# Moving the expert split from five pairs to six, with the last pair's routing, table building and result loading rescheduled

A Trainium2 kernel in raw Bass, reviewed for correctness before it was run.

## The reference

~~~python
import numpy as np
import jax
import jax.numpy as jnp
def _softmax(x, axis=-1):
    return jax.nn.softmax(x, axis=axis)
def _gelu(x):
    return jax.nn.gelu(x, approximate=True)
def _silu(x):
    return jax.nn.silu(x)
def _sigmoid(x):
    return jax.nn.sigmoid(x)
def _layernorm(x, axis=-1, eps=1e-05):
    m = jnp.mean(x, axis=axis, keepdims=True)
    v = jnp.var(x, axis=axis, keepdims=True)
    return (x - m) / jnp.sqrt(v + eps)
def _scatter_add(tgt, idx, src, axis=0):
    return tgt.at[idx].add(src)
def _segment_sum(src, seg, n):
    return jax.ops.segment_sum(src, seg, n)
kernel_name = 'mk_conv_attn_hybrid_d2_conv_nchw512_r4_95f944'
def setup_inputs(seed: int=0):
    np.random.seed(seed)
    _w = jnp.asarray
    def _rec_inputs():
        import jax
        import jax.numpy as jnp
        _gk = jax.random.key(seed)
        x = -0.000125 + 0.9999 * jax.random.normal(jax.random.fold_in(_gk, 1), (16, 128, 16, 16), jnp.float32)
        return x
    x = _rec_inputs()
    def _L0_conv_setup():
        import jax, jax.numpy as jnp
        import numpy as np
        B, C, H, W, K = (16, 128, 16, 16, 7)
        LN_EPS = 1e-05
        key = jax.random.key(seed)
        ks = jax.random.split(key, 6)
        x = jax.random.normal(ks[0], (B, C, H, W), dtype=jnp.float32)
        K_w = jax.random.normal(ks[1], (K * K, C), dtype=jnp.float32) * 0.02
        K_b = jnp.zeros((K * K,), dtype=jnp.float32)
        conv0_w = jax.random.normal(ks[2], (C, C), dtype=jnp.float32) * 0.02
        conv0_b = jnp.zeros((C,), dtype=jnp.float32)
        ln_w = jnp.ones((C, K, K), dtype=jnp.float32)
        ln_b = jnp.zeros((C, K, K), dtype=jnp.float32)
        conv1_w = jax.random.normal(ks[3], (C, C), dtype=jnp.float32) * 0.02
        conv1_b = jnp.zeros((C,), dtype=jnp.float32)
        return {'x': x, 'K_w': K_w, 'K_b': K_b, 'conv0_w': conv0_w, 'conv0_b': conv0_b, 'ln_w': ln_w, 'ln_b': ln_b, 'conv1_w': conv1_w, 'conv1_b': conv1_b}
    _L0_conv_all = _L0_conv_setup()
    _L0_conv_in = {k: v for k, v in _L0_conv_all.items() if k in ('K_w', 'K_b', 'conv0_w', 'conv0_b', 'ln_w', 'ln_b', 'conv1_w', 'conv1_b')}
    del _L0_conv_all
    def _L1_attn_setup():
        import jax, jax.numpy as jnp
        import numpy as np
        key = jax.random.key(seed)
        x = jax.random.normal(key, (8, 512, 128), dtype=jnp.float32)
        return {'x': x}
    _L1_attn_all = _L1_attn_setup()
    _L1_attn_in = {k: v for k, v in _L1_attn_all.items() if k in ()}
    del _L1_attn_all
    def _L1_ffn_setup():
        import jax, jax.numpy as jnp
        import numpy as np
        B, S, D = (4, 512, 128)
        E, H, K = (8, 256, 2)
        def _moe_forward(x, router_w, router_b, w1, b1, wg, bg, wv, bv, w2, b2):
            b, s, d = x.shape
            xf = x.reshape(-1, d)
            T = xf.shape[0]
            scores = xf @ router_w + router_b
            probs = jax.nn.softmax(scores, axis=-1)
            topk_p, topk_i = jax.lax.top_k(probs, K)
            gates = jnp.zeros((T, E), xf.dtype).at[jnp.arange(T)[:, None], topk_i].set(topk_p)
            h = jnp.einsum('td,edh->teh', xf, w1) + b1[None]
            gated = jax.nn.silu(jnp.einsum('teh,ehf->tef', h, wg) + bg[None]) * (jnp.einsum('teh,ehf->tef', h, wv) + bv[None])
            y = jnp.einsum('tef,efd->ted', gated, w2) + b2[None]
            out = jnp.einsum('ted,te->td', y, gates)
            return out.reshape(b, s, d)
        key = jax.random.key(seed)
        ks = jax.random.split(key, 8)
        s_in = 0.02
        return {'x': jax.random.normal(ks[0], (B, S, D), jnp.float32), 'router_w': jax.random.normal(ks[1], (D, E), jnp.float32) * s_in, 'router_b': jnp.zeros((E,), jnp.float32), 'w1': jax.random.normal(ks[2], (E, D, H), jnp.float32) * s_in, 'b1': jnp.zeros((E, H), jnp.float32), 'wg': jax.random.normal(ks[3], (E, H, H), jnp.float32) * s_in, 'bg': jnp.zeros((E, H), jnp.float32), 'wv': jax.random.normal(ks[4], (E, H, H), jnp.float32) * s_in, 'bv': jnp.zeros((E, H), jnp.float32), 'w2': jax.random.normal(ks[5], (E, H, D), jnp.float32) * s_in, 'b2': jnp.zeros((E, D), jnp.float32)}
    _L1_ffn_all = _L1_ffn_setup()
    _L1_ffn_in = {k: v for k, v in _L1_ffn_all.items() if k in ('router_w', 'router_b', 'w1', 'b1', 'wg', 'bg', 'wv', 'bv', 'w2', 'b2')}
    del _L1_ffn_all
    return {'x': x, 'L0_conv_K_w': _L0_conv_in['K_w'], 'L0_conv_K_b': _L0_conv_in['K_b'], 'L0_conv_conv0_w': _L0_conv_in['conv0_w'], 'L0_conv_conv0_b': _L0_conv_in['conv0_b'], 'L0_conv_ln_w': _L0_conv_in['ln_w'], 'L0_conv_ln_b': _L0_conv_in['ln_b'], 'L0_conv_conv1_w': _L0_conv_in['conv1_w'], 'L0_conv_conv1_b': _L0_conv_in['conv1_b'], 'L1_ffn_router_w': _L1_ffn_in['router_w'], 'L1_ffn_router_b': _L1_ffn_in['router_b'], 'L1_ffn_w1': _L1_ffn_in['w1'], 'L1_ffn_b1': _L1_ffn_in['b1'], 'L1_ffn_wg': _L1_ffn_in['wg'], 'L1_ffn_bg': _L1_ffn_in['bg'], 'L1_ffn_wv': _L1_ffn_in['wv'], 'L1_ffn_bv': _L1_ffn_in['bv'], 'L1_ffn_w2': _L1_ffn_in['w2'], 'L1_ffn_b2': _L1_ffn_in['b2']}
def reference(x, L0_conv_K_w, L0_conv_K_b, L0_conv_conv0_w, L0_conv_conv0_b, L0_conv_ln_w, L0_conv_ln_b, L0_conv_conv1_w, L0_conv_conv1_b, L1_ffn_router_w, L1_ffn_router_b, L1_ffn_w1, L1_ffn_b1, L1_ffn_wg, L1_ffn_bg, L1_ffn_wv, L1_ffn_bv, L1_ffn_w2, L1_ffn_b2):
    import jax
    import jax.numpy as jnp
    def _L0_conv_ref(x, K_w, K_b, conv0_w, conv0_b, ln_w, ln_b, conv1_w, conv1_b):
        import jax, jax.numpy as jnp
        import numpy as np
        B, C, H, W, K = (16, 128, 16, 16, 7)
        LN_EPS = 1e-05
        b, c, h, w = x.shape
        kk = K_w.shape[0]
        k = int(round(kk ** 0.5))
        hw = h * w
        query = x.reshape(b, c, hw)
        key = jnp.einsum('bchw,oc->bohw', x, K_w) + K_b[None, :, None, None]
        key = key.reshape(b, kk, hw).transpose(0, 2, 1)
        key = jax.nn.softmax(key, axis=1)
        filters = jnp.einsum('bcn,bnk->bck', query, key).reshape(b, c, k, k)
        filters = jnp.einsum('bcij,oc->boij', filters, conv0_w) + conv0_b[None, :, None, None]
        mean = jnp.mean(filters, axis=(1, 2, 3), keepdims=True)
        var = jnp.var(filters, axis=(1, 2, 3), keepdims=True)
        filters = (filters - mean) * jax.lax.rsqrt(var + LN_EPS)
        filters = filters * ln_w[None] + ln_b[None]
        filters = jax.nn.relu(filters)
        filters = jnp.einsum('bcij,oc->boij', filters, conv1_w) + conv1_b[None, :, None, None]
        wgt = filters.reshape(b * c, 1, k, k)
        x_r = x.reshape(1, b * c, h, w)
        pad = k // 2
        out = jax.lax.conv_general_dilated(x_r, wgt, window_strides=(1, 1), padding=[(pad, pad), (pad, pad)], feature_group_count=b * c, dimension_numbers=('NCHW', 'OIHW', 'NCHW'))
        return out.reshape(b, c, h, w)
    def _L1_attn_ref(x):
        import jax, jax.numpy as jnp
        import numpy as np
        q = jnp.tanh(x)
        scale = 1.0 / jnp.sqrt(jnp.asarray(x.shape[-1], dtype=x.dtype))
        scores = jnp.einsum('bsd,btd->bst', q, q) * scale
        a = jax.nn.softmax(scores, axis=-1)
        return jnp.einsum('bst,btd->bsd', a, x)
    def _L1_ffn_ref(x, router_w, router_b, w1, b1, wg, bg, wv, bv, w2, b2):
        import jax, jax.numpy as jnp
        import numpy as np
        B, S, D = (4, 512, 128)
        E, H, K = (8, 256, 2)
        def _moe_forward(x, router_w, router_b, w1, b1, wg, bg, wv, bv, w2, b2):
            b, s, d = x.shape
            xf = x.reshape(-1, d)
            T = xf.shape[0]
            scores = xf @ router_w + router_b
            probs = jax.nn.softmax(scores, axis=-1)
            topk_p, topk_i = jax.lax.top_k(probs, K)
            gates = jnp.zeros((T, E), xf.dtype).at[jnp.arange(T)[:, None], topk_i].set(topk_p)
            h = jnp.einsum('td,edh->teh', xf, w1) + b1[None]
            gated = jax.nn.silu(jnp.einsum('teh,ehf->tef', h, wg) + bg[None]) * (jnp.einsum('teh,ehf->tef', h, wv) + bv[None])
            y = jnp.einsum('tef,efd->ted', gated, w2) + b2[None]
            out = jnp.einsum('ted,te->td', y, gates)
            return out.reshape(b, s, d)
        return _moe_forward(x, router_w, router_b, w1, b1, wg, bg, wv, bv, w2, b2)
    def _gn(v, G=32, eps=1e-05):
        B_, C_, H_, W_ = v.shape
        g = v.reshape(B_, G, C_ // G, H_, W_)
        m = jnp.mean(g, axis=(2, 3, 4), keepdims=True)
        s = jnp.var(g, axis=(2, 3, 4), keepdims=True)
        return ((g - m) / jnp.sqrt(s + eps)).reshape(v.shape)
    def _ln_c(v, eps=1e-06):
        m = jnp.mean(v, axis=1, keepdims=True)
        s = jnp.var(v, axis=1, keepdims=True)
        return (v - m) / jnp.sqrt(s + eps)
    def _ln_t(v, eps=1e-05):
        m = jnp.mean(v, axis=-1, keepdims=True)
        s = jnp.var(v, axis=-1, keepdims=True)
        return (v - m) / jnp.sqrt(s + eps)
    def _to_tokens(v):
        B_, C_, H_, W_ = v.shape
        return v.reshape(B_, C_, H_ * W_).transpose(0, 2, 1)
    def _from_tokens(t, like):
        B_, C_, H_, W_ = like.shape
        return t.transpose(0, 2, 1).reshape(B_, C_, H_, W_)
    x = x + _L0_conv_ref(_gn(x), L0_conv_K_w, L0_conv_K_b, L0_conv_conv0_w, L0_conv_conv0_b, L0_conv_ln_w, L0_conv_ln_b, L0_conv_conv1_w, L0_conv_conv1_b)
    t = _to_tokens(x)
    t = t + _L1_attn_ref(_ln_t(t))
    t = t + _L1_ffn_ref(_ln_t(t), L1_ffn_router_w, L1_ffn_router_b, L1_ffn_w1, L1_ffn_b1, L1_ffn_wg, L1_ffn_bg, L1_ffn_wv, L1_ffn_bv, L1_ffn_w2, L1_ffn_b2)
    x = _from_tokens(t, x)
    return x
_drawn_inputs = setup_inputs
def setup_inputs(seed=0):
    import zlib
    import numpy as np
    out = dict(_drawn_inputs(seed))
    spreads = {'L0_conv_K_b': (0.0, 2.0),
     'L0_conv_conv0_b': (0.0, 0.1),
     'L0_conv_ln_w': (1.0, 0.2),
     'L0_conv_ln_b': (0.0, 0.1),
     'L0_conv_conv1_b': (0.0, 0.1),
     'L1_ffn_router_b': (0.0, 0.8),
     'L1_ffn_b1': (0.0, 0.8),
     'L1_ffn_bg': (0.0, 0.8),
     'L1_ffn_bv': (0.0, 0.8),
     'L1_ffn_b2': (0.0, 2.0)}
    factors = {'L1_ffn_router_w': 5.451,
     'L1_ffn_w1': 8.0,
     'L1_ffn_wg': 8.0,
     'L1_ffn_wv': 8.0,
     'L1_ffn_w2': 8.0}
    for name, (base, spread) in spreads.items():
        noise = np.random.default_rng([zlib.crc32(name.encode()), seed]).standard_normal(out[name].shape)
        drawn = base * np.exp(spread * noise) if base else spread * noise
        out[name] = jnp.asarray(drawn.astype(out[name].dtype))
    for name, factor in factors.items():
        out[name] = (out[name] * factor).astype(out[name].dtype)
    return out
~~~

## The kernel before

This version passed the check below.

Parts that the change does not touch are left out, as marked.

~~~python
from contextlib import ExitStack
import numpy as np
import concourse.bass as bass
from concourse import mybir
F32 = mybir.dt.float32
BF16 = mybir.dt.bfloat16
F32R = mybir.dt.float32r
U32 = mybir.dt.uint32
I32 = mybir.dt.int32
ALU = mybir.AluOpType
ACT = mybir.ActivationFunctionType
AX = mybir.AxisListType
P = 128
BATCH, C, SIDE_IN, TAPS = 16, 128, 16, 7
HW = SIDE_IN * SIDE_IN
KK = TAPS * TAPS
KKP = 64
GROUP = C // 32
PAIRS = BATCH // 2
CHUNKS = HW // P
TILES = 2 * CHUNKS
PAIR_TOKENS = 2 * HW
TOKENS = BATCH * HW
EXPERTS, HID = 8, 256
EPS = 1e-5
PAD = TAPS // 2
SIDE = SIDE_IN + PAD
FREQS = (SIDE * SIDE + 1) // 2
WIDE = 121
REST = FREQS - WIDE
IM_ROW = 64
BOTH = IM_ROW + REST
REGION = TOKENS + P
ROWS = EXPERTS * REGION + P
ROW = C + 4
SPLIT = 5
FULL = 2 * SPLIT * PAIR_TOKENS // P - (EXPERTS - 1)
EARLY = 2 * SPLIT * PAIR_TOKENS // P + EXPERTS - 1
BLOCKS = 2 * TOKENS // P + EXPERTS - 1
UPTO = (SPLIT, PAIRS)
RING = 14
SKIP = 1 << 20
def constants():
    k = np.arange(P)
    ident = np.eye(P)
    group = (k[:, None] // GROUP == k[None, :] // GROUP) / GROUP
    mean = np.full((P, P), 1.0 / (C * KK))
    before = (k[:, None] < k[None, :]).astype(np.float64)
    freq = [(0, 0)] + [(u, v) for u in range(SIDE) for v in range(SIDE)
                       if (u, v) < ((-u) % SIDE, (-v) % SIDE)]
    u, v = np.array(freq).T
    pos = np.arange(HW)
    angle = 2 * np.pi / SIDE * (np.outer(pos // SIDE_IN, u) + np.outer(pos % SIDE_IN, v))
    tap = np.arange(KK)
    shift = 2 * np.pi / SIDE * (np.outer(PAD - tap // TAPS, u) + np.outer(PAD - tap % TAPS, v))
    weight = np.where(np.arange(FREQS) == 0, 1.0, 2.0) / SIDE ** 2
    def both(top, bottom):
        gap = np.zeros((top.shape[0], IM_ROW - REST))
        return np.concatenate([top[:, WIDE:], gap, bottom[:, WIDE:]], 1)
    re, im = np.cos(angle), -np.sin(angle)
    fwd = np.concatenate([re[:, :WIDE], im[:, :WIDE], both(re, im)], 1)
# ... lines 62 to 71 left out
WIDTHS = {"ident": P, "group": P, "mean": P, "before": P, "fwd": CHUNKS * (2 * WIDE + BOTH),
          "tapf": 2 * WIDE + 2 * BOTH, "inv": 4 * HW}
STARTS = dict(zip(WIDTHS, np.cumsum([0] + list(WIDTHS.values())).tolist()))
CONST_COLS = sum(WIDTHS.values())
# ... lines 76 to 80 left out
def build(nc, a_in, out):
    ctx = ExitStack()
    def sb(name, shape, dt=F32):
        return ctx.enter_context(nc.sbuf_tensor(name, shape, dt))
    def sem(name):
        return ctx.enter_context(nc.semaphore(name))
    with ctx:
        rows_dram = nc.dram_tensor("rows_dram", (ROWS, ROW), F32, kind="Internal").ap()
        moe_dram = nc.dram_tensor("moe_dram", (2 * TOKENS, C), F32, kind="Internal").ap()
# ... lines 90 to 190 left out
        banks = [ctx.enter_context(nc.psum_tensor(f"bank{i}", [P, 512], F32)) for i in range(8)]
# ... lines 192 to 238 left out
        STAGES = 7
        rounds = PAIRS + STAGES - 3
        LAST = PAIRS - 1
        experts = expert_programs(sb, sem, out, dict(
            rows_dram=rows_dram, moe_dram=moe_dram, ident=ident, ident_mean=const[:, 0:2 * P], iota8=iota8, base=base,
            b2_all=b2_all, w_high=w_high, w_low=w_low, w2_all=w2_all, t2=t2, first=xt, banks=banks, sent=sent, ld_w2=ld_w2, ld_b2=ld_b2,
# ... lines 245 to 250 left out
        N, A, B, D, E = 0, 1, 2, 4, 5
        CC = 3
# ... lines 253 to 260 left out
        with nc.Block() as block:
            @block.sync
            def _(sp):
# ... lines 264 to 300 left out
                sp.dma_start(b2_all[:, :], a_in["b2"].rearrange("e c -> (e c)").partition_broadcast(P)).then_inc(ld_b2, 16)
                experts["sync"](sp)
            @block.gpsimd
            def _(pool):
# ... lines 305 to 313 left out
                pool.wait_ge(iota_ready, 4)
                experts["constants"](pool)
                def dispatch(f, tiles):
                    for t in tiles:
                        for k in range(2):
                            pool.indirect_dma_start(
                                rows_dram, bass.IndirectOffsetOnAxis(ap=slot[:, f % 2, 2 * t + k:2 * t + k + 1], axis=0),
                                row[:, f % 2, t, k, :], None).then_inc(sent[f % 2], 16)
                for i in range(rounds):
                    n, a, b, c, d, e, f = stages(i)
                    if f is not None:
# ... lines 325 to 342 left out
                    if d is not None:
                        pool.wait_ge(ln2_var_done, d + 1)
                        after(pool, z2_done, d)
                        pool.tensor_tensor(ln2_rstd[:, :], ln2_var[:, :], minus_half[:, :], ALU.pow).then_inc(ln2_rstd_done, 1)
                dispatch(LAST - 1, range(1, TILES))
                def last_dispatch(t):
                    pool.wait_ge(row_done, PAIRS)
                    pool.wait_ge(row2_done, PAIRS)
                    dispatch(LAST, range(t, t + 1))
                experts["gpsimd"](pool, last_dispatch)
            @block.scalar
            def _(act):
# ... lines 355 to 366 left out
                def weights_exp(e):
                    act.wait_ge(lshift_done, e + 1)
                    after(act, row_done, e)
                    act.activation(lexp[:, :, :].rearrange("p t e -> p (t e)"),
                                   lshift[:, :, :].rearrange("p t e -> p (t e)"), ACT.Exp).then_inc(lexp_done, 1)
                for i in range(rounds):
                    n, a, b, c, d, e, _ = stages(i)
                    x = expert_in(i)
# ... lines 375 to 446 left out
                    if n is not None:
# ... lines 448 to 453 left out
                        last.then_inc(g_done, 1)
                experts["scalar"](act, lambda: router_input(LAST), lambda: second_row(LAST), lambda: weights_exp(LAST))
            @block.vector
            def _(dve):
# ... lines 458 to 511 left out
                def logits_of(e):
                    source = bank_t if e == LAST else bank_b
                    dve.wait_ge(logit_psum, e + 1)
                    dve.tensor_copy(logits[:, :, :].rearrange("p t e -> p (t e)"), source[:, 0:TILES * EXPERTS]).then_inc(logits_done, 1)
# ... lines 516 to 541 left out
                    dve.reciprocal(lrec[:, :], lsum[:, :]).then_inc(route_step, 1)
                def weights_of(e):
                    dve.wait_ge(route_step, 7 * e + 5)
                    dve.tensor_tensor(row[:, e % 2, :, :, C], lexp[:, :, 0:2], spread(lrec[:, :], 2, 2), ALU.mult)
                def positions_of(e):
                    source = bank_t if e == LAST else bank_b
                    dve.wait_ge(rank_psum, e + 1)
                    after(dve, base_done, e)
                    dve.tensor_tensor(base[:, e + 1, :], base[:, e, :], source[:, 96:96 + EXPERTS], ALU.add).then_inc(base_done, 1)
                    dve.tensor_tensor(pos[:, :, :], source[:, 64:96].rearrange("p (t e) -> p t e", t=TILES),
                                      spread(base[:, e, :], 1, TILES), ALU.add).then_inc(pos_done, 1)
                def chosen_positions_of(e):
                    dve.wait_ge(pos_done, e + 1)
                    for k in range(2):
                        last = dve.tensor_tensor(posk[:, :, k, :], chosen[:, :, k, :], pos[:, :, :], ALU.mult)
                    last.then_inc(route_step, 1)
                def slots_of(e):
                    dve.wait_ge(route_step, 7 * e + 6)
                    dve.reduce_sum(slotf[:, :], posk[:, :, :, :].rearrange("p t k e -> p (t k) e"), AX.X).then_inc(route_step, 1)
                def slot_indices_of(e):
                    dve.wait_ge(route_step, 7 * e + 7)
                    dve.tensor_copy(slot[:, e % 2, :], slotf[:, :]).then_inc(row_done, 1)
                def last_pair(j):
                    if j == 2:
                        rows_of(LAST)
                    if j == 7:
                        logits_of(LAST)
                    if j == 8:
                        best_of(LAST)
                    if j == 9:
                        best_index_of(LAST)
                    if j == 10:
                        chosen_of(LAST)
                    if j == 11:
                        either_of(LAST)
                    if j == 12:
                        exp_sum_of(LAST)
                    if j == 13:
                        exp_reciprocal_of(LAST)
                    if j == 14:
                        weights_of(LAST)
                    if j == 14:
                        positions_of(LAST)
                    if j == 15:
                        chosen_positions_of(LAST)
                    if j == 16:
                        slots_of(LAST)
                    if j == 17:
                        slot_indices_of(LAST)
                    if j == 3:
                        experts["second_table"](dve, 0)
                    if 18 <= j <= 21:
                        experts["second_table"](dve, j - 17)
                    if j == 25:
                        experts["table"](dve, 1)
                for i in range(rounds):
                    n, a, b, c, d, e, _ = stages(i)
                    x = expert_in(i)
                    if i == 1:
                        dve.wait_ge(ld_c1, 32)
                        dve.tensor_copy(before[:, :], cst("before")).then_inc(const_ready, 1)
                        dve.wait_ge(ld_router, 32)
                        dve.tensor_tensor(router_d[:, :], router_w, router_0[:, :], ALU.subtract).then_inc(router_sub, 1)
                        dve.wait_ge(router_sub, 1)
                        dve.tensor_copy(router_d[0:1, :], router_b[:, :]).then_inc(router_done, 1)
                        experts["triangle"](dve)
                    if b is not None:
                        dve.wait_ge(fmean_psum, b + 1)
                        after(dve, fsqs_done, b)
                        dve.tensor_tensor(fcen[:, :, :], f0[:, :, :], spread(bank_b[:, 128:130], 2, KK), ALU.subtract).then_inc(fcen_done, 1)
                    if a is not None:
                        dve.wait_ge(keys_done, a + 1)
                        dve.reduce_max(kmax[:, :], bank_k[:, 0:HW], AX.X).then_inc(key_step, 1)
                    if e is not None:
                        rows_of(e)
                        if e == LAST - 1:
                            experts["table"](dve, 0)
                    if a is not None:
                        dve.wait_ge(key_step, 2 * a + 1)
                        dve.tensor_tensor(ksum_b[:, :], kmax[:, :], key_b, ALU.add).then_inc(key_step, 1)
                        dve.wait_ge(key_step, 2 * a + 2)
                        after(dve, kexp_done, a)
                        dve.tensor_tensor(kshift[:, :], key_b, ksum_b[:, :], ALU.subtract).then_inc(kshift_done, 1)
                    if x is not None and b is None and a is not None:
                        weight_bias(x)
                    if c is not None:
                        products(c)
                    if b is not None:
                        dve.wait_ge(fcen_done, b + 1)
                        dve.tensor_tensor(flw[:, :, :], fcen[:, :, :], spread(ln_w, 1, 2), ALU.mult).then_inc(flw_done, 1)
                    if c is not None:
                        spectrum(c)
                    if a is not None:
                        dve.wait_ge(kexp_done, a + 1)
                        dve.reciprocal(krec[:, :], ktot[:, :]).then_inc(krec_done, 1)
                    if c is not None:
                        rest_products(c)
                    if n is not None:
                        dve.wait_ge(ld_x[n % 2], 16 * (n // 2 + 1))
                        for s in range(2):
                            last = dve.bn_stats(gn_raw[:, n % 2, s, :], xc[:, n % 2, s * HW:(s + 1) * HW])
                        last.then_inc(gn_step, 1)
                    if e is not None:
                        if e == 0:
                            dve.wait_ge(iota_ready, 4)
                        logits_of(e)
                    if e is not None:
                        best_of(e)
                        best_index_of(e)
                    if n is not None:
                        dve.wait_ge(gn_step, 3 * n + 1)
                        for s in range(2):
                            last = dve.bn_aggr(gn_mv[:, n % 2, s, :], gn_raw[:, n % 2, s, :])
                        last.then_inc(gn_mv_done, 1)
                    if e is not None:
                        chosen_of(e)
                    if b is not None:
                        dve.wait_ge(fvar_psum, b + 1)
                        dve.tensor_scalar(fvar[:, :], bank_b[:, 132:134], EPS, None, ALU.add).then_inc(fvar_done, 1)
                    if e is not None:
                        either_of(e)
                        exp_sum_of(e)
                    if x is not None and a is not None:
                        if b is not None:
                            weight_bias(x)
                        low_part(x)
                    if n is not None:
                        dve.wait_ge(gn_avg, n + 1)
                        dve.tensor_tensor(gn_dev[:, :], gn_mv[:, n % 2, :, 0], bank_d1[:, 0:2], ALU.subtract).then_inc(gn_step, 1)
                        dve.tensor_copy(gn_mean[:, n % 2, :], bank_d1[:, 0:2])
                        dve.wait_ge(gn_step, 3 * n + 2)
                        dve.tensor_tensor(gn_sq[:, :], gn_dev[:, :], gn_dev[:, :], ALU.mult).then_inc(gn_step, 1)
                    if e is not None:
                        exp_reciprocal_of(e)
                    if n is not None:
                        dve.wait_ge(gn_step, 3 * n + 3)
                        dve.tensor_tensor(gn_e2[:, :], gn_sq[:, :], gn_mv[:, n % 2, :, 1], ALU.add).then_inc(gn_e2_done, 1)
                    if b is not None:
                        dve.wait_ge(frstd_done, b + 1)
                        dve.wait_ge(flw_done, b + 1)
                        for s in range(2):
                            last = dve.scalar_tensor_tensor(fln[:, s, :], flw[:, s, :], frstd[:, s:s + 1], ln_b, ALU.mult, ALU.add)
                        last.then_inc(fln_done, 1)
                    if e is not None:
                        weights_of(e)
                    if b is not None:
                        dve.wait_ge(fln_done, b + 1)
                        dve.tensor_scalar(frelu[:, :, :], fln[:, :, :], 0.0, None, ALU.max).then_inc(frelu_done, 1)
# ... lines 690 to 731 left out
                    if d is not None:
                        dve.wait_ge(arec_done, d + 1)
                        dve.wait_ge(attn_psum, d + 1)
                        for t in range(TILES):
                            h, s = divmod(t, 2)
                            last = dve.scalar_tensor_tensor(t2[:, d, t, :], bank_o[:, t * C:(t + 1) * C], arec[:, s, h:h + 1],
                                                            t1[:, d % 2, t, :], ALU.mult, ALU.add)
                        last.then_inc(t2_done, 1)
                        dve.wait_ge(t2_done, d + 1)
                        layer_norm_stats(t2[:, d], ln2_raw, ln2_mv, ln2_var, ln2_step, ln2_var_done, d)
                    if e == SPLIT - 1:
                        experts["first_table"](dve)
                    if x is not None and a is None:
                        weight_bias(x)
# ... lines 746 to 749 left out
                    if expert_in(i + 1) is not None:
                        weight_differences(expert_in(i + 1))
                experts["vector"](dve, last_pair)
            @block.tensor
            def _(pe):
# ... lines 755 to 765 left out
                def router_input(i, e):
                    after(pe, gt_done, through(i, A))
                    after(pe, qt_done, through(i, D))
                    if e >= PAIRS - 3 and e < LAST:
                        keep_busy(bank_t[:, 0:2 * P], 1)
                    pe.wait_ge(z2_done, e + 1)
# ... lines 772 to 774 left out
                def router(i, e):
                    bank = bank_t if e == LAST else bank_b
                    if e == 0:
                        pe.wait_ge(router_done, 1)
                    after(pe, fcen_done, through(i, B))
                    after(pe, filt_done, through(i - 1, B))
                    after(pe, pos_done, e)
                    if e >= PAIRS - 3 and e < LAST:
                        keep_busy(bank[:, 2 * P:4 * P], 2)
                    pe.wait_ge(z2t_done, e + 1)
# ... lines 785 to 787 left out
                def ranks(i, e):
                    bank = bank_t if e == LAST else bank_b
                    if e == 0:
                        pe.wait_ge(const_ready, 1)
# ... lines 792 to 809 left out
                def features_of_z(i, d):
                    after(pe, gt_done, through(i, A))
                    after(pe, z2t_done, through(i - 1, E))
                    after(pe, qt_done, d)
                    if d == LAST:
                        keep_busy(bank_t[:, 0:2 * P], 3)
                    pe.wait_ge(z_done, d + 1)
                    for t in range(TILES):
                        h, s = divmod(t, 2)
                        last = pe.transpose(bank_t[:, s * HW + h * P:s * HW + (h + 1) * P], z[:, d % 2, t, :], ident)
                    last.then_inc(zt_psum, 1)
# ... lines 821 to 827 left out
                for i in range(rounds):
# ... lines 829 to 906 left out
                        pe.matmul(bank_b[:, 132:134], mean_all, fsqs[:, :], start=True, stop=True).then_inc(fvar_psum, 1)
                    if x is not None and b is not None and a is not None:
                        expert_weights(i, x)
                    if a is not None:
                        if a == 0:
                            keep_busy(bank_o[:, 0:2 * P], 5)
                        pe.wait_ge(kprob_done, a + 1)
                        for h in range(CHUNKS):
                            last = pe.transpose(bank_k[:, HW + h * P:HW + (h + 1) * P], kprob[:, h * P:(h + 1) * P], ident)
                        last.then_inc(pt_psum, 1)
                    if n is not None:
                        pe.wait_ge(gn_mv_done, n + 1)
                        after(pe, zhat_done, 2 * through(i, CC))
                        pe.matmul(bank_d1[:, 0:2], group_avg, gn_mv[:, n % 2, :, 0], start=True, stop=True).then_inc(gn_avg, 1)
                    if c is not None:
                        pe.wait_ge(zhat_done, 2 * (c + 1))
                        after(pe, t2_done, through(i - 1, D))
                        after(pe, t1_done, c)
                        for h in range(CHUNKS):
                            for r in range(4):
                                last = pe.matmul(bank_o[:, h * 2 * C:(h + 1) * 2 * C], inv[0:tile_rows[r], r, h * P:(h + 1) * P],
                                                 zhat[0:tile_rows[r], r, :], start=(r == 0), stop=(r == 3))
                        last.then_inc(conv_psum, 1)
                    if d is not None and c is None:
                        attention(i, d)
                    if e is not None:
                        ranks(i, e)
                    if n is not None:
                        if c is None:
                            keep_busy(bank_o[:, 0:2 * P], (0, 1, 5)[i])
                        pe.wait_ge(gn_e2_done, n + 1)
                        pe.matmul(bank_d1[:, 4:6], group_avg, gn_e2[:, :], start=True, stop=True).then_inc(gn_avg2, 1)
                    if a is not None:
                        pe.wait_ge(pt_done, a + 1)
                        pe.wait_ge(gt_done, a + 1)
                        for s in range(2):
                            for h in range(CHUNKS):
                                last = pe.matmul(bank_k[:, s * KKP:(s + 1) * KKP], gt[:, a % 2, h, s * C:(s + 1) * C],
                                                 pt[:, h, s * KKP:(s + 1) * KKP], start=(h == 0), stop=(h == CHUNKS - 1))
                        last.then_inc(fraw_psum, 1)
                    if d is not None and c is not None:
                        attention(i, d)
                    if b is not None:
                        pe.wait_ge(frelu_done, b + 1)
                        after(pe, pos_done, through(i, E))
                        for s in range(2):
                            last = pe.matmul(bank_b[0:KK, 256 + s * C:256 + (s + 1) * C], frelu[:, s, :], c1_t, start=True, stop=True)
                        last.then_inc(filt_psum, 1)
                    if x is not None and a is None:
                        expert_weights(i, x)
                    if i == 0:
                        pe.wait_ge(ld_bias, 32)
                        pe.transpose(bank_b[0:EXPERTS * 4, 0:P], bgv[:, :], ident).then_inc(bgt_psum, 1)
                    if i == 1:
                        pe.wait_ge(bgt_done, 1)
                    if i == rounds - 2:
                        experts["table_columns"](pe, 0)
                def last_pair(j):
                    if j == 4:
                        router_input(rounds, LAST)
                    if j == 6:
                        router(rounds, LAST)
                    if j == 13:
                        ranks(rounds, LAST)
                    if j == 23:
                        experts["table_columns"](pe, 1)
                experts["tensor"](pe, last_pair)
def expert_programs(sb, sem, out, g):
    rows_dram, moe_dram, ident, banks = g["rows_dram"], g["moe_dram"], g["ident"], g["banks"]
    ident_mean = g["ident_mean"]
    iota8, base, w_high, w_low, w2_all, t2, y_first = g["iota8"], g["base"], g["w_high"], g["w_low"], g["w2_all"], g["t2"], g["first"]
    b2_all = g["b2_all"]
    E, NB, U = EXPERTS, BLOCKS, RING
    A = FULL
    NTHR = TOKENS // P
    ZERO = EXPERTS * REGION
    region = sb("region", [P, 2, E])
    threshold = sb("threshold", [P, NTHR])
    channel = sb("channel", [P, 1])
    channel_rows = sb("channel_rows", [P, 1])
    iota17 = sb("iota17", [P, 2 * E + 1])
    last_row = sb("last_row", [P, NTHR])
    count = sb("count", [P, E])
    more = sb("more", [P, E, NTHR])
    nblk = sb("nblk", [P, 2 * E])
    begun = sb("begun", [P, 2 * E])
    ceiling = sb("ceiling", [P, E])
    room = sb("room", [P, E])
    cumt = sb("cumt", [P, 2 * E, 2 * E])
    upto = sb("upto", [P, 2 * E, 2 * E])
# ... lines 997 to 1006 left out
    block_expert = sb("block_expert", [P, 1])
    table = sb("table", [1, 2, 2, P], I32)
    pad_at = sb("pad_at", [1, E], I32)
    pad_row = sb("pad_row", [P, ROW])
# ... lines 1011 to 1027 left out
    S = {n: sem("moe_" + n) for n in names}
    xs_loaded = [sem(f"moe_xs_loaded{u}") for u in range(U)]
    ys_sent = [sem(f"moe_ys_sent{u}") for u in range(U)]
    y_loaded = [sem(f"moe_y_loaded{p}") for p in range(PAIRS)]
    def half_of(j):
        return int(j >= A)
    def entry(j):
        return j - A * half_of(j)
    def constants_(pool):
        pool.memset(pad_row[:, :], 0.0)
        pool.iota(region[:, :, :], pattern=[[0, 2], [REGION, E]], base=0, channel_multiplier=0, allow_small_or_imprecise_dtypes=True)
        pool.iota(threshold[:, :], pattern=[[P, NTHR]], base=0, channel_multiplier=0, allow_small_or_imprecise_dtypes=True)
        pool.iota(last_row[:, :], pattern=[[P, NTHR]], base=P - 1, channel_multiplier=0, allow_small_or_imprecise_dtypes=True)
        pool.iota(channel[:, :], pattern=[[0, 1]], base=0, channel_multiplier=1, allow_small_or_imprecise_dtypes=True)
        pool.iota(channel_rows[:, :], pattern=[[0, 1]], base=0, channel_multiplier=P, allow_small_or_imprecise_dtypes=True)
        pool.iota(iota17[:, :], pattern=[[1, 2 * E + 1]], base=0, channel_multiplier=0, allow_small_or_imprecise_dtypes=True)
        pool.iota(offset[:, 2 * E:], pattern=[[0, 1]], base=ZERO, channel_multiplier=-P,
                  allow_small_or_imprecise_dtypes=True).then_inc(S["consts"], 1)
        pool.wait_ge(S["consts"], 1)
        pool.iota(pad_row[:, C + 1:C + 2].bitcast(U32), pattern=[[0, 1]], base=SKIP, channel_multiplier=1).then_inc(S["consts"], 1)
        pool.wait_ge(S["consts"], 2)
        pool.dma_start(rows_dram[ZERO:ZERO + P, :], pad_row[:, :]).then_inc(S["zeros_sent"], 16)
    def gpsimd(pool, last_dispatch):
        for j in range(NB):
            u = j % U
            pool.wait_ge(S["ys_done"], j + 1)
            pool.indirect_dma_start(moe_dram, bass.IndirectOffsetOnAxis(ap=xs[:, u, C + 1:C + 2].bitcast(U32), axis=0),
                                    ys[:, u, :], None, bounds_check=2 * TOKENS - 1, oob_is_err=False).then_inc(ys_sent[u], 16)
            t, k = divmod(j - 18, 2)
            if 0 <= t < TILES and k == 0:
                last_dispatch(t)
    def load_result(queue, p, k):
        halves = moe_dram.rearrange("(k n p t) c -> k n p (t c)", k=2, n=P, t=TILES)
        into = y_second[p] if k else y_first[:, p, :, :]
        queue.dma_start(into.rearrange("n t c -> n (t c)"), halves[k, :, p]).then_inc(y_loaded[p], 16)
    def all_sent(queue, count):
        for u in range(U):
            queue.wait_ge(ys_sent[u], 16 * len(range(u, count, U)))
    def store(queue, p):
        queue.wait_ge(S["sum_done"], p + 1)
        queue.dma_start(out[:, p], y_second[p]).then_inc(S["stored"], 16)
    def sync(sp):
        def write_pads():
            sp.wait_ge(S["pad_at_ready"], 1)
            sp.wait_ge(S["consts"], 2)
            for e in range(E):
                row0 = sp.value_load(pad_at[0:1, e:e + 1], min_val=0, max_val=ZERO)
                sp.dma_start(rows_dram[bass.ds(row0, P), :], pad_row[:, :]).then_inc(S["pads_sent"], 16)
        def rows_ready(k):
            if k == 1:
                write_pads()
            sp.wait_ge(S["table_ready"], k + 1)
            if k == 1:
                sp.wait_ge(S["zeros_sent"], 16)
                sp.wait_ge(S["pads_sent"], 16 * E)
            for s in range(2):
                sp.wait_ge(g["sent"][s], 16 * 2 * TILES * len(range(s, UPTO[k], 2)))
        for j in range(NB):
            u = j % U
            if entry(j) == 0:
                rows_ready(half_of(j))
            if j >= U:
                sp.wait_ge(ys_sent[u], 16 * (j // U))
            row0 = sp.value_load(table[0:1, half_of(j), 0, entry(j):entry(j) + 1], min_val=0, max_val=ZERO)
            sp.dma_start(xs[:, u, :], rows_dram[bass.ds(row0, P), :]).then_inc(xs_loaded[u], 16)
            p = j - (EARLY + U - 1)
            if p == 0:
                all_sent(sp, EARLY)
            if 0 <= p < SPLIT:
                load_result(sp, p, 0)
                load_result(sp, p, 1)
        for p in range(SPLIT):
            store(sp, p)
        all_sent(sp, NB)
        for p in range(SPLIT, PAIRS):
            load_result(sp, p, 0)
        for p in range(SPLIT, PAIRS):
            store(sp, p)
        sp.wait_ge(S["stored"], 16 * PAIRS)
    def scalar(act, transposed_rows, second_row, weights_exp):
        def high_part(j):
            act.wait_ge(S["xt_psum"], j + 1)
            act.activation(x_high[:, j % 2, :], bank_x[j % 2][:, 0:P], ACT.Copy).then_inc(S["xhigh_done"], 1)
        def gatedt_copy(j):
            act.wait_ge(S["gt_psum"], j + 1)
            act.activation(gatedt[:, j % 2, :], bank_g[:, 0:HID], ACT.Copy).then_inc(S["gt_done"], 1)
        high_part(0)
        for j in range(NB):
            if j < NB - 1:
                high_part(j + 1)
            act.wait_ge(S["h_psum"], j + 1)
            act.activation(silu[:, j % 2, :], bank_h[j % 2][:, 0:HID], ACT.Silu).then_inc(S["silu_done"], 1)
            if j > 0:
                gatedt_copy(j - 1)
            if j == 5:
                transposed_rows()
            if j == 6:
                second_row()
            if j == 11:
                weights_exp()
        gatedt_copy(NB - 1)
        all_sent(act, NB)
        for p in range(SPLIT, PAIRS):
            load_result(act, p, 1)
    def triangle(dve):
        dve.wait_ge(S["consts"], 1)
        dve.tensor_tensor(upto[:, :, :], spread(iota17[:, 0:2 * E], 2, 2 * E), spread(iota17[:, 0:2 * E], 1, 2 * E), ALU.is_ge).then_inc(S["triangle"], 1)
    def chain_from(dve, n):
        at = [n]
        def then(instruction):
            at[0] += 1
            instruction.then_inc(S["chain"], 1)
            dve.wait_ge(S["chain"], at[0])
        return then
    def first_table(dve):
        then = chain_from(dve, 0)
        dve.wait_ge(S["consts"], 1)
        dve.wait_ge(S["triangle"], 1)
        dve.wait_ge(g["base_done"], SPLIT)
        then(dve.tensor_tensor(count[:, :], base[:, SPLIT, :], region[:, 0, :], ALU.subtract))
        then(dve.tensor_tensor(more[:, :, :], spread(count[:, :], 2, NTHR), spread(last_row[:, :], 1, E), ALU.is_gt))
        then(dve.reduce_sum(nblk[:, 0:E], more[:, :, :], AX.X))
        then(dve.tensor_tensor(cumt[:, 0:E, 0:E], upto[:, 0:E, 0:E], spread(nblk[:, 0:E], 1, E), ALU.mult))
        then(dve.reduce_sum(cum[:, 0:E], cumt[:, 0:E, 0:E], AX.X))
# ... lines 1152 to 1158 left out
        dve.tensor_tensor(block_row[:, :], start[:, :], channel_rows[:, :], ALU.add).then_inc(S["block_ready"], 1)
    def second_table(dve, part):
        if part == 0:
            then = chain_from(dve, 9)
# ... lines 1163 to 1186 left out
        if part == 4:
# ... lines 1188 to 1195 left out
            dve.tensor_tensor(block_row[:, :], start[:, :], channel_rows[:, :], ALU.add).then_inc(S["block_ready"], 1)
    def table_columns(pe, k):
        bank = bank_t if k else bank_k
        pe.wait_ge(S["block_ready"], k + 1)
# ... lines 1200 to 1205 left out
    def table_copy(dve, k):
        bank = bank_t if k else bank_k
        dve.wait_ge(S["table_psum"], k + 1)
        dve.tensor_copy(table[:, k, :, :].rearrange("o r j -> o (r j)"), bank[0:1, 0:2 * P]).then_inc(S["table_ready"], 1)
    def vector(dve, last_pair):
        dve.wait_ge(g["ld_b2"], 16)
# ... lines 1212 to 1215 left out
        def scale(j):
            u = j % U
            e = dve.value_load(table[0:1, half_of(j), 1, entry(j):entry(j) + 1], min_val=0, max_val=E - 1)
            dve.wait_ge(S["y_psum"], j + 1)
            if j >= U:
# ... lines 1221 to 1229 left out
        low_part(0)
        for j in range(NB):
            if j < NB - 1:
                low_part(j + 1)
            dve.wait_ge(S["silu_done"], j + 1)
# ... lines 1235 to 1238 left out
            last_pair(j)
            p, k = divmod(j - max(NB - 2 * SPLIT - 4, EARLY + 4), 2)
            if 0 <= p < SPLIT:
                if k == 0:
                    first_sum(p)
                else:
                    second_sum(p)
        scale(NB - 2)
        scale(NB - 1)
        for p in range(SPLIT, PAIRS):
            first_sum(p)
            second_sum(p)
    def tensor(pe, last_pair):
# ... lines 1252 to 1254 left out
        def expert_of(j):
            return pe.value_load(table[0:1, half_of(j), 1, entry(j):entry(j) + 1], min_val=0, max_val=E - 1)
        def x_transpose(j):
            if j == 1:
# ... lines 1259 to 1293 left out
        x_transpose(0)
        for j in range(NB):
            if j < NB - 1:
                x_transpose(j + 1)
            hidden_high(j, known[j])
            if j < NB - 1:
                known[j + 1] = expert_of(j + 1)
            hidden_low(j, known[j])
# ... lines 1302 to 1305 left out
            last_pair(j)
        gated_transpose(NB - 1)
        down(NB - 2, known[NB - 2])
        down(NB - 1, known[NB - 1])
    return {"constants": constants_, "gpsimd": gpsimd, "sync": sync, "scalar": scalar, "triangle": triangle,
            "first_table": first_table, "second_table": second_table, "table": table_copy, "table_columns": table_columns, "vector": vector, "tensor": tensor}
def kernel(**inputs):
    import concourse.bacc as bacc
# ... lines 1314 to 1345 left out
    aps = {k: nc.dram_tensor("in_" + k, v.shape, mybir.dt.from_np(v.dtype), kind="ExternalInput").ap() for k, v in arrays.items()}
    out = nc.dram_tensor("out", (P, PAIRS, TILES, C), F32, kind="ExternalOutput").ap()
# ... lines 1348 to 1352 left out
~~~

## The change

The expert phase starts on blocks already full after the first `SPLIT` pairs, while the last pairs are still being routed. Raising `SPLIT` from 5 to 6 puts more blocks in the first table, which leaves more time to route the last pair and dispatch its rows before the second table is needed. The first table's transpose moves from the end of round 10 into the last round, and its copy moves later in the last round. The last pair's routing steps and dispatches are spread over later blocks, and result loads for the first six pairs are tied to the last six block loads.

~~~diff
--- before.py
+++ after.py
@@ -32,9 +32,9 @@
 BOTH = IM_ROW + REST
 REGION = TOKENS + P
 ROWS = EXPERTS * REGION + P
 ROW = C + 4
-SPLIT = 5
+SPLIT = 6
 FULL = 2 * SPLIT * PAIR_TOKENS // P - (EXPERTS - 1)
 EARLY = 2 * SPLIT * PAIR_TOKENS // P + EXPERTS - 1
 BLOCKS = 2 * TOKENS // P + EXPERTS - 1
 UPTO = (SPLIT, PAIRS)
@@ -563,37 +563,37 @@
                     dve.tensor_copy(slot[:, e % 2, :], slotf[:, :]).then_inc(row_done, 1)
                 def last_pair(j):
                     if j == 2:
                         rows_of(LAST)
-                    if j == 7:
+                    if j == 10:
                         logits_of(LAST)
-                    if j == 8:
+                    if j == 11:
                         best_of(LAST)
-                    if j == 9:
+                    if j == 12:
                         best_index_of(LAST)
-                    if j == 10:
+                    if j == 13:
                         chosen_of(LAST)
-                    if j == 11:
+                    if j == 14:
                         either_of(LAST)
-                    if j == 12:
+                    if j == 16:
                         exp_sum_of(LAST)
-                    if j == 13:
+                    if j == 17:
                         exp_reciprocal_of(LAST)
-                    if j == 14:
+                    if j == 18:
                         weights_of(LAST)
-                    if j == 14:
+                    if j == 19:
                         positions_of(LAST)
-                    if j == 15:
+                    if j == 20:
                         chosen_positions_of(LAST)
-                    if j == 16:
+                    if j == 21:
                         slots_of(LAST)
-                    if j == 17:
+                    if j == 22:
                         slot_indices_of(LAST)
                     if j == 3:
                         experts["second_table"](dve, 0)
-                    if 18 <= j <= 21:
-                        experts["second_table"](dve, j - 17)
-                    if j == 25:
+                    if 23 <= j <= 26:
+                        experts["second_table"](dve, j - 22)
+                    if j == 30:
                         experts["table"](dve, 1)
                 for i in range(rounds):
                     n, a, b, c, d, e, _ = stages(i)
                     x = expert_in(i)
@@ -613,10 +613,8 @@
                         dve.wait_ge(keys_done, a + 1)
                         dve.reduce_max(kmax[:, :], bank_k[:, 0:HW], AX.X).then_inc(key_step, 1)
                     if e is not None:
                         rows_of(e)
-                        if e == LAST - 1:
-                            experts["table"](dve, 0)
                     if a is not None:
                         dve.wait_ge(key_step, 2 * a + 1)
                         dve.tensor_tensor(ksum_b[:, :], kmax[:, :], key_b, ALU.add).then_inc(key_step, 1)
                         dve.wait_ge(key_step, 2 * a + 2)
@@ -660,8 +658,10 @@
                         dve.tensor_scalar(fvar[:, :], bank_b[:, 132:134], EPS, None, ALU.add).then_inc(fvar_done, 1)
                     if e is not None:
                         either_of(e)
                         exp_sum_of(e)
+                        if e == LAST - 1:
+                            experts["table"](dve, 0)
                     if x is not None and a is not None:
                         if b is not None:
                             weight_bias(x)
                         low_part(x)
@@ -928,8 +928,10 @@
                                                  zhat[0:tile_rows[r], r, :], start=(r == 0), stop=(r == 3))
                         last.then_inc(conv_psum, 1)
                     if d is not None and c is None:
                         attention(i, d)
+                    if i == rounds - 1:
+                        experts["table_columns"](pe, 0)
                     if e is not None:
                         ranks(i, e)
                     if n is not None:
                         if c is None:
@@ -958,18 +960,16 @@
                         pe.wait_ge(ld_bias, 32)
                         pe.transpose(bank_b[0:EXPERTS * 4, 0:P], bgv[:, :], ident).then_inc(bgt_psum, 1)
                     if i == 1:
                         pe.wait_ge(bgt_done, 1)
-                    if i == rounds - 2:
-                        experts["table_columns"](pe, 0)
                 def last_pair(j):
-                    if j == 4:
+                    if j == 5:
                         router_input(rounds, LAST)
-                    if j == 6:
+                    if j == 8:
                         router(rounds, LAST)
-                    if j == 13:
+                    if j == 17:
                         ranks(rounds, LAST)
-                    if j == 23:
+                    if j == 28:
                         experts["table_columns"](pe, 1)
                 experts["tensor"](pe, last_pair)
 def expert_programs(sb, sem, out, g):
     rows_dram, moe_dram, ident, banks = g["rows_dram"], g["moe_dram"], g["ident"], g["banks"]
@@ -1052,9 +1052,9 @@
             u = j % U
             pool.wait_ge(S["ys_done"], j + 1)
             pool.indirect_dma_start(moe_dram, bass.IndirectOffsetOnAxis(ap=xs[:, u, C + 1:C + 2].bitcast(U32), axis=0),
                                     ys[:, u, :], None, bounds_check=2 * TOKENS - 1, oob_is_err=False).then_inc(ys_sent[u], 16)
-            t, k = divmod(j - 18, 2)
+            t, k = divmod(j - 23, 3)
             if 0 <= t < TILES and k == 0:
                 last_dispatch(t)
     def load_result(queue, p, k):
         halves = moe_dram.rearrange("(k n p t) c -> k n p (t c)", k=2, n=P, t=TILES)
@@ -1089,9 +1089,9 @@
             if j >= U:
                 sp.wait_ge(ys_sent[u], 16 * (j // U))
             row0 = sp.value_load(table[0:1, half_of(j), 0, entry(j):entry(j) + 1], min_val=0, max_val=ZERO)
             sp.dma_start(xs[:, u, :], rows_dram[bass.ds(row0, P), :]).then_inc(xs_loaded[u], 16)
-            p = j - (EARLY + U - 1)
+            p = j - (NB - SPLIT)
             if p == 0:
                 all_sent(sp, EARLY)
             if 0 <= p < SPLIT:
                 load_result(sp, p, 0)
@@ -1118,13 +1118,13 @@
             act.wait_ge(S["h_psum"], j + 1)
             act.activation(silu[:, j % 2, :], bank_h[j % 2][:, 0:HID], ACT.Silu).then_inc(S["silu_done"], 1)
             if j > 0:
                 gatedt_copy(j - 1)
-            if j == 5:
+            if j == 6:
                 transposed_rows()
-            if j == 6:
+            if j == 7:
                 second_row()
-            if j == 11:
+            if j == 14:
                 weights_exp()
         gatedt_copy(NB - 1)
         all_sent(act, NB)
         for p in range(SPLIT, PAIRS):
~~~

## The check

The check is the build for the chip, then a run in the instruction-level simulator with its race detector on. The run must end, and the outputs must be finite and agree with the reference within bounds. The ways it can end:

A. it passes
B. a data race: two accesses to the same memory (SBUF, PSUM or DRAM) that nothing orders, a PSUM bank conflict among them
C. a semaphore race: a wait that different increments can meet, or an increment or clear that is not ordered with a wait and can change what the wait sees
D. deadlock or hang: instructions wait on each other for ever, whether the build finds the cycle, the simulator stops, or the run times out
E. NaN or inf turns up in an output or on the way
F. wrong values: finite, but they differ from the reference by more than the check allows
G. a read of memory that was never written or still holds another tile's data, or an access out of bounds
H. the build refuses the kernel: no space, an operand or instruction that the hardware rules do not allow, or a check of the builder such as low-precision accumulation
I. the chip stops the program with an error

## The review, before the run

**Constants.** `FULL` goes from 33 to 41, `EARLY` from 47 to 55, and `BLOCKS` stays 71. Six pairs make 6144 = 48·128 rows. Remainders over eight experts sum to at most 7·128, so 41 full blocks always exist and at most 55 blocks hold early rows. The second table has 30 entries, within its 128 columns.

**First table.** `first_table` runs when `e == 5`, in round 10. It waits `base_done` ≥ 6, which `positions_of(5)` reaches in that round, and reads `base[:, 6, :]`. PE waits for `block_ready` in round 11, so the old place in round 10 had to move.

**Cycle in round 11 (least trust).** DVE now stops in `table(dve, 0)` after `exp_sum_of(6)`. PE reaches `table_columns` only after `attention(11, 7)`. A hang needs attention to require DVE work placed later.
- `router_input` waits `qt_done` through this round's D stage. So z and tanh of pair 7 already precede `logits_of(6)`.
- Attention's remaining inputs should be ScalarE exponentials. The reciprocal is used only in `t2`.
- DVE already waited behind this attention, because `positions_of(6)` needs `ranks`, which follows it.
- What remains is an unseen ScalarE wait on `exp_reciprocal_of` or `weights_of`. `weights_of` increments no semaphore, so such a wait is unlikely.

**`bank_k`.** The old version held the table there from the end of round 10 until DVE read it in round 11. Other PE writes to it early in round 11 would already have raced. After the change, `ranks` no longer implies that the copy is done, because `either_of` now precedes it. The first expert transpose should still be ordered: `xs_loaded` follows SP's wait on `table_ready`. An ungated filler matmul on this bank at the start of the expert phase would race, but none is visible.

**First-half rows.** `rows_ready(0)` waits `sent[0]` and `sent[1]` ≥ 384, for pairs 0,2,4 and 1,3,5. Pair 5's last dispatches are issued in round 11, without needing an expert block. Later pairs reuse the `row` parity, which should be gated on the earlier sends, as before.

**Last pair.**
- Rows are written at DVE j=2 and transposed at PE 5. ScalarE copies at 6, PE routes at 8, and DVE reads logits at 10.
- ScalarE exponentiates at 14 and DVE sums at 16. `either_of` at 14 precedes ranks at PE 17 and positions at DVE 19.
- Slots finish at 22. Table parts 1–4 run at 23–26, PE columns at 28, the copy at 30.
- Every step is called once, in the old order, and each consumer follows its producer.
- Dispatch tiles fall at Pool j=23, 26, 29, 32. Tile 3 needs only `ys_done` ≥ 33, while SP first needs all sends at j=41. Blocks through 40 are loadable without them, so there is no cycle.

**Result loads.** The old start would now be j=68, leaving room for only three of six pairs. `p = j - (NB - SPLIT)` gives j=65..70, p=0..5. At j=65 the ring proves only block 51 sent, so `all_sent(sp, EARLY)` now really waits for blocks 52–54. Those and the look-ahead blocks behind them were loaded earlier, and DVE's first sum comes only in trip 59, so this cannot hang. Same-slot increments are ordered by the ring.

**Sums.** The DVE start is max(55, 59) = 59, so p=0..5 with k=0,1 fills j=59..70 exactly. `first_sum(0)` needs sends through block 54. Assuming the two-block lag implied by the final `scale(NB - 2)`, `scale(57)` is already done. `first_sum(5)` at 69 needs SP j=70, hence block 56, which is also scaled.

**Aliasing.** `y_first` is `xt`, dead by then. `y_second[5]` is now filled before the last blocks finish. That is a race only if its storage overlaps an expert buffer, and its definition is not shown.

**Numerics and layout.** Arithmetic and dtypes are unchanged. The tails use `range(SPLIT, PAIRS)` on every queue.

Chances: A 75%, B 8%, C 2%, D 8%, E 1%, F 3%, G 1%, H 1%, I 1%.

Forecast: A

## The result

The version passed the check. It also gave the right result on a Trainium2 chip.

## An earlier try

An earlier version of this change deadlocked:

~~~text
DeadlockException: Deadlock detected!
simulate(): machine quiescent with 21 timeline(s) still parked — deadlock:
  core 0 I-1320: parked on SemWait { wait: SyncWait { sync_type: semaphore, id: 217, ant_name: Some("moe_sum_done"), wait_mode: sem_ge_imm, wait_value: Some(4), wait_reg: None }, receive_overhead_ns: 0 }
  core 0 I-1923: parked on SemWait { wait: SyncWait { sync_type: semaphore, id: 215, ant_name: Some("moe_ys_done"), wait_mode: sem_ge_imm, wait_value: Some(65), wait_reg: None }, receive_overhead_ns: 8 }
  core 0 I-2779: parked on SemWait { wait: SyncWait { sync_type: semaphore, id: 209, ant_name: Some("moe_h_psum"), wait_mode: sem_ge_imm, wait_value: Some(68), wait_reg: None }, receive_overhead_ns: 8 }
  core 0 I-2781: parked on DeviceAcquire { device: Engine { engine: Activation, component: WAIT_STAGE }, role: OTHER, parts: DeviceParts { mask: 65535, mode: 0 } }
  core 0 I-2783: parked on DeviceAcquire { device: Engine { engine: Activation, component: WAIT_STAGE }, role: OTHER, parts: DeviceParts { mask: 65535, mode: 0 } }
[cut]
~~~

From that version to this one:

~~~diff
--- before.py
+++ after.py
@@ -1084,19 +1084,19 @@
                 sp.wait_ge(g["sent"][s], 16 * 2 * TILES * len(range(s, UPTO[k], 2)))
         for j in range(NB):
             u = j % U
             if entry(j) == 0:
                 rows_ready(half_of(j))
             if j >= U:
                 sp.wait_ge(ys_sent[u], 16 * (j // U))
             row0 = sp.value_load(table[0:1, half_of(j), 0, entry(j):entry(j) + 1], min_val=0, max_val=ZERO)
             sp.dma_start(xs[:, u, :], rows_dram[bass.ds(row0, P), :]).then_inc(xs_loaded[u], 16)
-            p = j - (EARLY + U - 1)
+            p = j - (NB - SPLIT)
             if p == 0:
                 all_sent(sp, EARLY)
             if 0 <= p < SPLIT:
                 load_result(sp, p, 0)
                 load_result(sp, p, 1)
         for p in range(SPLIT):
             store(sp, p)
         all_sent(sp, NB)
         for p in range(SPLIT, PAIRS):
~~~

## Which parts matter

Each of these was run through the same check:

- the change without its part at lines 36 to 36 (from `SPLIT = 5`) of the kernel before: deadlocked ("DeadlockException: Deadlock detected! / simulate(): machine quiescent with 21 timeline(s) still parked — deadlock: /   core 0 I-10219: parked on DeviceAcquire { device: Engine { engine: PE, component: WAIT_STAGE }, role: OTHER, parts: DeviceParts { mask: 65535, mode: 0 } }")
- the change without its part at lines 567 to 595 (from `if j == 7:`) of the kernel before: deadlocked ("DeadlockException: Deadlock detected! / simulate(): machine quiescent with 12 timeline(s) still parked — deadlock: /   core 0 I-1685: parked on SemWait { wait: SyncWait { sync_type: semaphore, id: 215, ant_name: Some("moe_ys_done"), wait_mode: sem_ge_imm, wait_value: Some(12), wait_reg: None }, receive_overhead_ns: 8 }")
- the change without its part at lines 617 to 664 (from `if e == LAST - 1:`) of the kernel before: passed the check

## Why

**Result loads.** With `SPLIT = 6`, `EARLY` is 2·6·512/128 + 7 = 55 and `BLOCKS` stays 71. SP now uses `p = j - (NB - SPLIT)`, so j = 65..70 issue both loads for pairs 0..5.

The earlier try kept `p = j - (EARLY + U - 1)`, which is j − 68. Trips 68, 69 and 70 loaded pairs 0, 1 and 2, and the loop ended with pairs 3, 4 and 5 never loaded.

- SP left its loop and entered `for p in range(SPLIT): store(sp, p)`. It passed three stores and parked on `moe_sum_done` ≥ 4, which is `store(sp, 3)`.
- DVE runs `first_sum(3)` in trip 59 + 6 = 65. Its body is left out, but nothing in SP's program could still load pair 3.
- The dump agrees. Pool waits for `moe_ys_done` ≥ 65, so block 63 was the last one scaled. That is DVE stopped in trip 65 with `scale` lagging two blocks.

SP therefore waits for a sum that needs a load SP would have to issue itself. The one-line correction removed the deadlock.

The new start is also early enough. SP at j = 65 needs slot 9's fourth send, block 51, and `all_sent(sp, EARLY)` needs sends through block 54. DVE in trip 59 has already scaled block 57.

**Last pair's dispatch against the second half.** SP enters `rows_ready(1)` at j = `FULL` = 41 and waits there for every dispatch. Pool sends tile 3 after `ys_done` ≥ 33, at j = 32. Blocks up to 40 load without those sends, so block 32 completes.

With `SPLIT = 5` left in place, `FULL` is 33. SP stops before loading block 33. PE in trip 32 calls `x_transpose(33)` before `hidden_high(32, …)`, so block 32 is never computed. Pool then never reaches j = 32, and tile 3 is never sent. That run deadlocked. Its printed text shows only a queued PE instruction, so the chain is read from the code; the body of `x_transpose` is partly left out, so its wait for the load is inferred.

**Routing order inside the expert loop.** A consumer's trip must not come so early that its producer's trip still needs work the consumer's engine issues later. ScalarE runs `weights_exp` at j = 14, and DVE runs `exp_sum_of` at 16.

With the old DVE trips, `exp_sum_of` falls at 12. ScalarE's trip 14 waits `h_psum` ≥ 15 before it calls `weights_exp`. Hidden block 14 should need `low_part(14)`, which DVE issues in trip 13. DVE stops in trip 12 and never issues it. That run deadlocked with Pool on `moe_ys_done` ≥ 12: block 10 was the last scaled, exactly trip 12 under the two-block lag. The bodies of `exp_sum_of` and `hidden_low` are left out, so those two waits are inferred.

**First table in round 11.** `first_table` now runs at e = 5, round 10. PE transposes after `attention(11, 7)`, and DVE copies after `exp_sum_of(6)`. The run that kept the DVE copy at its old place after `rows_of(e)` passed. So nothing PE does before `table_columns` needs DVE work placed after `rows_of(6)`, and this move is not needed to pass the check.

**Not settled.** Leaving out the PE move, or only the ScalarE shifts, was not run. The storage of `y_second` is not printed. The race detector reported nothing on it or on `bank_k`, but the ordering lines cannot be quoted.

## On a chip

This version also gave the right result on a Trainium2 chip, so the simulator's verdict is confirmed there for the run reported. By the Trainium skill (PSUM — Partial Sum Buffer), the hardware does not arbitrate two engines on one bank and quadrant, and near the edge of the overlap data can go wrong without an error. Nothing shown says how many chip runs were made or how wide the timing margins are.

## The review in hindsight

The forecast was right. The step that decided it was counting the result loads: "The old start would now be j=68, leaving room for only three of six pairs." That is exactly how the earlier try hung, and the review then checked that j=65..70 covers all six pairs and starts early enough for the sums. The `FULL` count was the second deciding step: "SP first needs all sends at j=41". The run with `SPLIT` left at 5 shows why this number matters.

One worry was not borne out, and one statement went beyond the printed code. The round 11 table copy was named as the place of least trust, yet the run with DVE's copy at its old place passed, so even the earlier copy does not hang. The review also said that the old place of the PE transpose in round 10 "had to move". The printed order does not show that: `ranks(10, 5)` precedes it on PE, so `first_table` could still finish on DVE, and leaving out that move was not run.

The routing trips were judged by "each consumer follows its producer". That was correct here. The review did not say how far ahead of its producer a consumer may sit before the pipeline stops, which is what the run with the old DVE trips exposes.

## What to carry to other kernels

When a constant that sizes a phase changes, recount every trip window derived from it and confirm that the loop still has enough trips to issue all the work; in the earlier try the loads of only three of six pairs fitted and the store loop waited for ever. When several engines each schedule steps by loop trip, check their trips against each other after any move: a consumer placed two trips before its producer deadlocks if the producer's trip needs the consumer engine's later work. Before gating a send on a finished block, check that this block and the look-ahead load behind it can finish without that send.
